# A change to a kernel

A Trainium2 kernel in raw Bass. Each change is traced through the code before it is run; then its result is given, and at the end why.

## The inputs

From the reference program:

~~~python
kernel_name = 'mk_gps_d2_gnn_r16_1d46fa'
~~~

The reference program's inputs, by name, type and shape:

~~~text
x: float32 [3125, 256]
src: int32 [100000]
dst: int32 [100000]
L0_gnn_W_ae: float32 [256, 512]
L0_gnn_b_ae: float32 [512]
L0_gnn_W1: float32 [512, 512]
L0_gnn_b1: float32 [512]
L0_gnn_W2: float32 [512, 256]
L0_gnn_b2: float32 [256]
L0_mix_Wq: float32 [256, 256]
L0_mix_Wkv: float32 [512, 256]
L0_mix_Wproj: float32 [256, 256]
L0_mix_bproj: float32 [256]
L0_ffn_W_gat: float32 [256, 16]
L0_ffn_att_src: float32 [4, 4]
L0_ffn_att_dst: float32 [4, 4]
L0_ffn_b_gat: float32 [16]
L0_ffn_ln_gamma: float32 [16]
L0_ffn_ln_beta: float32 [16]
L0_ffn_W1: float32 [4, 256, 512]
L0_ffn_b1: float32 [4, 512]
L0_ffn_W2: float32 [4, 512, 256]
L0_ffn_b2: float32 [4, 256]
L0_ffn_edge_index: int32 [2, 65536]
L1_gnn_W1: float32 [256, 256]
L1_gnn_W2: float32 [256, 256]
L1_mix_Wqkv: float32 [768, 256]
L1_mix_bqkv: float32 [768]
L1_mix_Wproj: float32 [256, 256]
L1_mix_bproj: float32 [256]
L1_mix_temperature: float32 [1, 8, 1, 1]
L1_ffn_Wr: float32 [256, 8]
L1_ffn_br: float32 [8]
L1_ffn_W1: float32 [8, 256, 256]
L1_ffn_b1: float32 [8, 256]
L1_ffn_g1: float32 [8, 256]
L1_ffn_be1: float32 [8, 256]
L1_ffn_m1: float32 [8, 256]
L1_ffn_v1: float32 [8, 256]
L1_ffn_W2: float32 [8, 256, 256]
L1_ffn_b2: float32 [8, 256]
L1_ffn_g2: float32 [8, 256]
L1_ffn_be2: float32 [8, 256]
L1_ffn_m2: float32 [8, 256]
L1_ffn_v2: float32 [8, 256]
L1_ffn_Wo: float32 [8, 256, 256]
L1_ffn_bo: float32 [8, 256]
~~~

## The kernel

This version passes the check below. Parts that the changes do not touch are left out, as marked.

~~~python
from contextlib import ExitStack, contextmanager
import concourse.bass as bass
from concourse import mybir
ALU = mybir.AluOpType
ACT = mybir.ActivationFunctionType
F32 = mybir.dt.float32
F32R = mybir.dt.float32r
BF16 = mybir.dt.bfloat16
FP16 = mybir.dt.float16
I32 = mybir.dt.int32
I16 = mybir.dt.int16
AX = mybir.AxisListType
RMAX = bass.bass_isa.ReduceOp.max
ds = bass.ds
N = 3125
C = 256
T = 25
P = N // T
G = 5
TG = T // G
# ... lines 21 to 27 left out
GW = T * 25
HEADS = 8
DH = C // HEADS
LN_EPS = 1e-5
# ... lines 32 to 34 left out
EXPERTS0 = 4
EW = 544
ELIST = 128 * EW
OWN = N // 125
SLOTS = 128
LISTROWS = ELIST // SLOTS + 125 + 1
# ... lines 41 to 43 left out
PIECE = 16
PIECES = EW // PIECE
FIVE = 5
# ... lines 47 to 52 left out
GAT = 24
ACCS = 20
BIG = 1.0e30
MIDS = 9
HROW = 16
TIERS = -(-T // MIDS)
TURNED = 96
GPIECE = 8
# ... lines 61 to 65 left out
X = DH + 1
def graph_kernel(nc, a, out):
    with ExitStack() as top:
        part_sems = []
        def sem(name):
            part_sems.append(nc.alloc_semaphore(name=name))
            return part_sems[-1]
# ... lines 73 to 76 left out
        def keep(name, shape, dt=F32):
            return top.enter_context(nc.sbuf_tensor(name, shape, dt))
        def dram(name, shape, dt=F32):
            return nc.dram_tensor(name, shape, dt, kind="Internal").ap()
        ps = top.enter_context(nc.psum_tensor("ps", [128, 8, 512], F32))
# ... lines 82 to 88 left out
        node_table = dram("node_table", (N, GAT))
        key_rows = dram("key_rows", (TURNED, 128), FP16)
# ... lines 91 to 97 stand in the diff
        dinv = keep("dinv", [P, T])
# ... lines 99 to 102 left out
        norm_stats = keep("norm_stats", [P, T, 6])
# ... lines 104 to 108 left out
        class Steps:
            def __init__(self, eng, finished):
                self.eng, self.sem, self.base, self.n = eng, finished, 0, 0
            def __call__(self, ins, by_itself=False):
                self.n += 1
                ins.then_inc(self.sem, 1)
# ... lines 115 to 118 left out
            def late(self, ins, behind):
                self.n += 1
                ins.then_inc(self.sem, 1)
# ... lines 122 to 135 left out
        def alone(eng, signal, value):
            eng.wait_ge(signal, value)
            eng.sem_inc(waits_met, 1)
# ... lines 139 to 154 left out
            def _(pool):
                nc.gpsimd.memset(ident[:], 0.0).then_inc(const_made, 1)
                nc.gpsimd.memset(ones[:], 1.0).then_inc(const_made, 1)
                pool.wait_ge(const_made, 2)
                nc.gpsimd.affine_select(out=ident[:], in_=ident[:], compare_op=ALU.not_equal, fill=1.0, base=0,
                                        pattern=[[-1, 128]], channel_multiplier=1).then_inc(const_made, 1)
                pool.wait_ge(const_made, 3)
# ... lines 162 to 168 left out
        with ExitStack() as phase:
            def s(name, shape, dt=F32):
                return phase.enter_context(nc.sbuf_tensor(name, shape, dt))
# ... lines 172 to 179 left out
                def q(name, shape, dt=F32):
                    return prep.enter_context(nc.sbuf_tensor(name, shape, dt))
# ... lines 182 to 286 left out
                def _(pe):
                    for kind, edge_rows in enumerate((own_in_rows, local_in_rows, val_in_rows)):
                        pe.wait_ge(owned, kind + 1)
                        for i, (b, n) in enumerate(ROW_BLOCKS):
                            last = nc.tensor.transpose(psflat[:, kind * 1024 + b:kind * 1024 + b + n],
                                                       edge_rows[0:n, i, :], ident[0:n, 0:n])
                        last.then_inc(turned, 1)
# ... lines 294 to 369 left out
            with ExitStack() as build, nc.Block() as block:
                def q(name, shape, dt=F32):
                    return build.enter_context(nc.sbuf_tensor(name, shape, dt))
# ... lines 373 to 397 left out
                SUM_BANK = (0, 2, 4, 0, 2)
                SUM_BACK = (2, 2, 5, 3, 3)
                @block.gpsimd
                def _(pool):
                    pool.wait_ge(most_ready, 2)
                    nc.gpsimd.partition_all_reduce(deg_all[:], deg_most[:], 128, RMAX).then_inc(most_reduced, 1)
# ... lines 404 to 570 left out
            def q(name, shape, dt=F32):
                return sorting.enter_context(nc.sbuf_tensor(name, shape, dt))
# ... lines 573 to 636 left out
            routed = sem("routed")
# ... lines 638 to 961 left out
            def __init__(self, tag, stack, width=C):
                self.width = width
                self.whole = stack.enter_context(nc.sbuf_tensor(f"{tag}_u", [P, T, width], F32))
                self.thirds = stack.enter_context(nc.sbuf_tensor(f"{tag}_u_thirds", [P, T, 3, width], BF16))
# ... lines 966 to 982 left out
                def s(name, shape, dt=F32):
                    return phase.enter_context(nc.sbuf_tensor(f"{tag}_{name}", shape, dt))
# ... lines 985 to 1106 left out
            def __init__(self, tag, near):
                self.near = near
                self.landed = [sem(f"{tag}_adj_landed{b}") for b in range(len(near))]
# ... lines 1110 to 1112 left out
        def aggregate_feed(tag, phase, parts, ahead, given=()):
# ... lines 1114 to 1245 left out
        with ExitStack() as layer:
# ... lines 1247 to 1249 left out
            with ExitStack() as conv:
                near = [conv.enter_context(nc.sbuf_tensor(f"near0_{b}", [128, WIDE], F32)) for b in range(2)]
# ... lines 1252 to 1260 left out
                    def s(name, shape, dt=F32):
                        return phase.enter_context(nc.sbuf_tensor(name, shape, dt))
# ... lines 1263 to 1273 left out
                    def _(sp):
                        with nc.allow_non_contiguous_dma(reason="biases as columns"):
                            load_all(sp, ((b1[:], column_chunks("L0_gnn_b1")), (w2[:], weight(a["L0_gnn_W2"]))), landed)
                        ahead_b.load(sp)
# ... lines 1278 to 1333 left out
                    def _(pe):
                        tensor(pe, begin(pe))
# ... lines 1336 to 1367 left out
                    def s(name, shape, dt=F32):
                        return phase.enter_context(nc.sbuf_tensor(name, shape, dt))
# ... lines 1370 to 1394 left out
                    def _(sp):
                        load_all(sp, ((wq[:], weight(a["L0_mix_WqT"])), (wkv[:], weight(a["L0_mix_WkvT"]))), landed)
# ... lines 1397 to 1485 left out
                    def s(name, shape, dt=F32):
                        return phase.enter_context(nc.sbuf_tensor(name, shape, dt))
# ... lines 1488 to 1502 left out
                    def _(sp):
                        load_all(sp, ((wproj[:], weight(a["L0_mix_WprojT"])), (bproj[:], rows("L0_mix_bproj", P))), landed)
# ... lines 1505 to 1558 left out
        gates = keep("gates", [P, T, EXPERTS0])
        with ExitStack() as layer:
# ... lines 1561 to 1564 left out
            gat_affine = layer.enter_context(nc.sbuf_tensor("gat_affine", [128, 3, 16], F32))
# ... lines 1566 to 1572 left out
                def s(name, shape, dt=F32):
                    return phase.enter_context(nc.sbuf_tensor(name, shape, dt))
# ... lines 1575 to 1657 left out
            with ExitStack() as routed:
                sums_got = routed.enter_context(nc.sbuf_tensor("sums_got", [128, OWN, ACCS], F32))
                with ExitStack() as phase, nc.Block() as block:
                    def s(name, shape, dt=F32):
                        return phase.enter_context(nc.sbuf_tensor(name, shape, dt))
# ... lines 1663 to 1667 left out
                    over = s("over", [128, 1])
# ... lines 1669 to 1691 stand in the diff
                    b2_parts = s("eb2_parts", [3, EXPERTS0 * C], BF16)
                    parts_ones = s("parts_ones0", [3, P], BF16)
                    b2_landed = sem("exp0_b2")
                    b2_ready = sem("exp0_b2_parts")
# ... lines 1696 to 1716 stand in the diff
                    got = [sem(f"att_got{q}") for q in range(4)]
# ... lines 1718 to 1727 left out
                    exp_out = sem("att_exp_out")
                    dve_step = sem("att_dve")
                    out_ready = sem("att_out_ready")
                    out_stored = sem("att_out_stored")
                    ends_ready = sem("att_ends")
                    ends_got = sem("att_ends_got")
# ... lines 1734 to 1758 left out
                    def make_hot(dve, b, two, i):
# ... lines 1760 to 1764 left out
                        ins.then_inc(hot_made, 1)
                    def pick_bank(i, k, many):
                        return ps[:, 5 + (i * PICKS + k) % 2, 0:many * MIDS * HROW]
                    def choose(dve, step, b, q, two, i):
                        for k, (first, many) in enumerate(TRIPLES):
                            at = ds((two * 2 + i) * GPIECE + first, many)
                            alone(dve, gathered, two * (2 * PICKS) + ((b * GPIECES + i) * PICKS + k + 1 + 2 * PICKS))
                            step(nc.vector.tensor_tensor(
                                chosen[:, 0:many, :, :],
                                pick_bank(i, k, many).rearrange("p (s c m) -> p s c m", m=MIDS, c=HROW),
                                mid_mask[:, at, :].unsqueeze(2).to_broadcast([128, many, HROW, MIDS]), ALU.mult))
# ... lines 1776 to 1782 stand in the diff
                            make_hot(dve, b, 0, i)
# ... lines 1784 to 1787 left out
                        for i in range(2):
# ... lines 1789 to 1795 stand in the diff
                                                         ALU.mult))
                            step(nc.vector.tensor_reduce(fetched[q][:, 0:TURNED, HROW + 4 * side:HROW + 4 * side + 4],
                                                         prod.rearrange("p n (h e) -> p n h e", e=4), AX.X, ALU.add))
                    def sum_up(dve, step, b, q, rows_got):
# ... lines 1800 to 1808 left out
                        for h in range(4):
                            step(nc.vector.tensor_tensor(dst_in[:, h, :], fetched[q][:, :, 20 + h], first_edge[:], ALU.mult))
                        for h in range(4):
# ... lines 1812 to 1830 stand in the diff
                            step(nc.vector.tensor_tensor(
                                terms[:, 4 * h:4 * h + 4, :], terms[:, 4 * h:4 * h + 4, :],
                                weight_in[:, h:h + 1, :].to_broadcast([128, 4, SLOTS]), ALU.mult))
                        for n in range(ACCS):
                            h = n // 4 if n < 16 else n - 16
                            term = terms[:, n, :] if n < 16 else weight_in[:, h, :]
                            step(nc.vector.tensor_tensor_scan(sums[:, n, 1:SLOTS + 1], decay[:, h, :], term,
                                                              sums[:, n, 0:1], ALU.mult, ALU.add))
                        step(nc.vector.tensor_copy(sums[:, :, 0:1], sums[:, :, SLOTS:SLOTS + 1]))
# ... lines 1840 to 1853 stand in the diff
                        decode(dve, step, 0, 0)
# ... lines 1855 to 1875 left out
                        dve.wait_ge(made, 2)
# ... lines 1877 to 1882 stand in the diff
                                sum_up(dve, step, i * 2 + q, q, i * (16 * SLOTS) + 16 * SLOTS)
                                decode(dve, step, i * 2 + (q + 2), q)
                                ask(dve, step)
                        step(nc.vector.scalar_tensor_tensor(ends[:], start2[:].to_broadcast([128, OWN]), float(SLOTS), ends2[:],
# ... lines 1887 to 1892 stand in the diff
                            alone(pool, rows_ready, n + 1)
                            pool.indirect_dma_start(out=listed[:], out_offset=None, in_=list2,
                                                    in_offset=bass.IndirectOffsetOnAxis(ap=row_i[:, 0:1], axis=0),
                                                    bounds_check=LISTROWS - 1, oob_is_err=False).then_inc(list_got, 16)
                        def store(b):
# ... lines 1898 to 1904 stand in the diff
                            for j in range(first, stop):
                                pool.indirect_dma_start(
                                    out=fetched[q][:, j, :], out_offset=None, in_=node_table,
                                    in_offset=bass.IndirectOffsetOnAxis(ap=src_idx[:, q, j:j + 1], axis=0),
                                    bounds_check=N - 1, oob_is_err=False).then_inc(got[q], 16)
# ... lines 1910 to 1913 left out
                        earlier = pool.value_load(block_pairs[0:1, 1:2], min_val=1, max_val=LISTROWS)
# ... lines 1915 to 1937 left out
                        for d in range(OWN):
                            pool.indirect_dma_start(out=sums_got[:, d, :], out_offset=None, in_=sums_flat,
                                                    in_offset=bass.IndirectOffsetOnAxis(ap=end_i[:, d:d + 1], axis=0),
                                                    bounds_check=LIST2 - 1, oob_is_err=False).then_inc(ends_got, 16)
                        pool.wait_ge(ends_got, 16 * OWN)
# ... lines 1943 to 1946 left out
                    rows_y = s("rows_y", [P, TG, C])
                    Y_BANK, Y_BACK = (2, 3, 4, 2, 3), (2, 2, 5, 3, 3)
                    b1_landed = sem("exp0_b1")
                    w_used = sem("exp0_w_used")
                    piece_done = sem("exp0_piece")
                    piece_out = sem("exp0_piece_out")
                    rows_done = sem("exp0_rows")
                    rows_out = sem("exp0_rows_out")
                    rows_stored = [sem(f"exp0_stored{j}") for j in range(TG)]
                    @block.sync
                    def _(sp):
                        def load(e):
# ... lines 1959 to 1967 left out
                        def store_rows(e, start, stop):
                            with sp.Fori(start, stop) as g:
                                for j in range(TG):
                                    t = g * TG + j
                                    alone(sp, rows_out, t + (e * T + TG + 1))
                                    sp.dma_start(expert_rows[ds(t * P, P), e, :], rows_y[:, j, :]
                                                 ).then_inc(rows_stored[j], 16)
                        def spread_keys(b):
                            alone(sp, key_out, b + 2)
# ... lines 1977 to 1983 stand in the diff
# ... lines 1984 to 1991 left out
# ... lines 1992 to 2003 stand in the diff
# ... lines 2004 to 2026 left out
                        def turn_key(b):
                            alone(pe, key_ready, b + 1)
                            alone(pe, key_out, b + 1)
                            nc.tensor.transpose(ps[0:TURNED, 7, 0:128], key_f[:], ident[:]).then_inc(key_back, 1)
# ... lines 2031 to 2068 left out
                    @block.scalar
# ... lines 2070 to 2077 stand in the diff
                            act.sem_inc(rows_stored[j], 16)
                        act.wait_ge(b1_landed, 16)
                        def expert(e, start, stop):
                            with act.Fori(start, stop) as g:
                                piece = 0
                                for first, n in HALVES:
                                    for m in range(4):
                                        alone(act, piece_done, g * 8 + (e * (8 * G) + piece + 1))
                                        nc.scalar.activation(hT[:, m, first:first + n], ps[:, piece % 2, 0:n], ACT.Gelu,
# ... lines 2087 to 2096 stand in the diff
                            nc.scalar.activation(key_turned[:], ps[0:TURNED, 7, 0:128], ACT.Copy).then_inc(key_out, 1)
# ... lines 2098 to 2105 left out
                        earlier = act.value_load(block_pairs[0:1, 1:2], min_val=1, max_val=LISTROWS)
# ... lines 2107 to 2110 left out
                        weigh(earlier * 2)
# ... lines 2112 to 2234 stand in the diff
            near = [scaled.enter_context(nc.sbuf_tensor(f"near1_{b}", [128, WIDE], F32)) for b in range(2)]
# ... lines 2236 to 2240 left out
            with ExitStack() as conv:
                aggT = conv.enter_context(nc.sbuf_tensor("aggT1", [128, 2, N], F32))
                aggregate_parts_and_transpose("agg1a", parts, aggT, ahead_a)
                with ExitStack() as phase, nc.Block() as block:
                    def s(name, shape, dt=F32):
                        return phase.enter_context(nc.sbuf_tensor(name, shape, dt))
# ... lines 2247 to 2251 left out
                    dve_step = sem("mlp1_dve")
# ... lines 2253 to 2255 left out
                    rows_out = sem("mlp1_rows_out")
                    @block.sync
                    def _(sp):
                        load_all(sp, ((w1[:], weight(a["L1_gnn_W1"])), (w2[:], weight(a["L1_gnn_W2"]))), landed)
                        ahead_b.load(sp)
# ... lines 2261 to 2305 left out
                def _(pe):
                    tensor(pe, begin(pe))
# ... lines 2308 to 2321 left out
            with ExitStack() as mix:
                HALF = DH // 2
                MAIN = HEADS * HALF * DH
                PRODUCTS = MAIN + HEADS * 2 * DH
# ... lines 2326 to 2340 left out
                    def s(name, shape, dt=F32):
                        return phase.enter_context(nc.sbuf_tensor(name, shape, dt))
# ... lines 2343 to 2579 left out
                with ExitStack() as phase, nc.Block() as block:
                    def s(name, shape, dt=F32):
                        return phase.enter_context(nc.sbuf_tensor(name, shape, dt))
# ... lines 2583 to 2598 left out
                    Y_BACK = (2, 2, 5, 3, 3)
# ... lines 2600 to 2693 left out
                    def s(name, shape, dt=F32):
                        return phase.enter_context(nc.sbuf_tensor(name, shape, dt))
# ... lines 2696 to 2707 left out
                    def _(sp):
                        load_all(sp, ((wproj[:], weight(a["L1_mix_WprojT"])), (bproj[:], rows("L1_mix_bproj", P))), landed)
# ... lines 2710 to 2789 left out
                def s(name, shape, dt=F32):
                    return phase.enter_context(nc.sbuf_tensor(name, shape, dt))
# ... lines 2792 to 2808 left out
                def _(sp):
                    for buf, name in zip(f_first, ("W1", "W2", "Wo")):
                        sp.dma_start(buf[:], weight(a[f"L1_ffn_{name}"][0, :, :])).then_inc(w_landed[0], 16)
                    sp.dma_start(bo[:].rearrange("p e c -> p (e c)"),
                                 a["L1_ffn_bo"].rearrange("e c -> (e c)").partition_broadcast(P)).then_inc(bo_landed, 16)
# ... lines 2814 to 2861 left out
                    def of_node(v):
                        return v.unsqueeze(2).to_broadcast([P, T, EXPERTS1])
# ... lines 2864 to 2871 left out
                def s(name, shape, dt=F32):
                    return phase.enter_context(nc.sbuf_tensor(name, shape, dt))
                w1, w2, wo = ([first, s(f"{n}_1", [128, 2, C])] for n, first in zip(("f1", "f2", "fo"), f_first))
                out_stored = sem("out_stored")
# ... lines 2876 to 2996 left out
~~~

## The check

Each version is built for the chip and then run in the instruction-level simulator with its race detector on. The run must end, and the outputs must be finite and agree with the reference within bounds. A version can fail by a data race, a semaphore race, a deadlock, NaN or inf, wrong values, a read of memory that it has not written, or a refusal by the build. The simulator fills memory that was never written with NaN and refuses most reads of bytes that still belong to an earlier tile.

## Change 1, to the kernel above

~~~diff
--- before.py
+++ after.py
@@ -91,7 +91,7 @@
         edge_sums = dram("edge_sums", (LISTROWS, SLOTS * ACCS))
         gates_dram = dram("gates_dram", (N, EXPERTS0))
         xn_spill = dram("xn_spill", (128, 2, N))
-        expert_rows = dram("expert_rows", (N, EXPERTS0, C))
+        expert_rows = dram("expert_rows", (N, EXPERTS0 - 1, C))
         xres = keep("xres", [P, T, C])
         ident = keep("ident", [128, 128])
         ones = keep("ones", [128, 128])
@@ -1669,23 +1669,37 @@
                     block_f = s("block_f", [128, 1])
                     block_g = s("block_g", [128, 1])
                     listed = s("listed", [128, SLOTS], I32)
+                    class Room:
+                        def __init__(self, name, words):
+                            self.whole, self.at = s(name, [128, words]), 0
+                        def take(self, n):
+                            self.at += n
+                            return self.whole[:, self.at - n:self.at]
+                        def take3(self, n, c):
+                            return self.take(n * c).rearrange("p (n c) -> p n c", c=c)
+                    last_room = Room("last_rows", 2 * SLOTS * GAT + TURNED * MIDS)
+                    rows_room = Room("rows_room", SLOTS * GAT + TURNED * 128 // 2 + TIERS * GPIECE * 128
+                                     + ACCS * (2 * SLOTS + 1) + 4 * (5 * SLOTS + 2))
+                    last_rows = last_room.whole[0:P, 0:T * C].rearrange("p (t c) -> p t c", c=C)
+                    rows_in = rows_room.whole[0:P, 0:T * (EXPERTS0 - 1) * C].rearrange("p (t e c) -> p t e c",
+                                                                                      e=EXPERTS0 - 1, c=C)
                     src_idx = s("src_idx", [128, 4, SLOTS], I32)
                     first_i = s("first_i", [128, 4, SLOTS], I32)
-                    fetched_whole = [s(f"fetched{q}", [128, SLOTS, GAT]) for q in range(3)]
+                    fetched = [(last_room, last_room, rows_room)[q].take3(SLOTS, GAT) for q in range(3)]
                     src_f = s("gat_src_f", [128, TURNED])
                     tile_f = s("gat_tile_f", [128, TURNED])
                     low_f = s("gat_low_f", [128, TURNED])
                     tier_f = s("gat_tier_f", [128, TURNED])
                     key_f = s("gat_key_f", [128, TURNED])
                     mids = s("gat_mids", [128, 2, TURNED])
-                    mid_mask = s("mid_mask", [128, TURNED, MIDS])
+                    mid_mask = last_room.take3(TURNED, MIDS)
                     mid_iota = s("mid_iota", [128, MIDS])
                     tier_iota = s("tier_iota", [128, TIERS])
                     key_turned = s("key_turned", [TURNED, 128], FP16)
-                    keys = s("gat_keys", [128, TURNED * 128], FP16)
-                    fetched = [whole[:] for whole in fetched_whole]
+                    keys = rows_room.take(TURNED * 128 // 2).bitcast(FP16)
                     fetched.append(keys[:, 0:2 * SLOTS * GAT].bitcast(F32).rearrange("p (n c) -> p n c", c=GAT))
-                    src_hot = [s(f"src_hot{i}", [128, TIERS, GPIECE * 128], BF16) for i in range(2)]
+                    src_hot = [rows_room.take(TIERS * GPIECE * 128 // 2).bitcast(BF16).rearrange("p (t n) -> p t n", t=TIERS)
+                               for i in range(2)]
                     chosen = s("gat_chosen", [128, 3, HROW, MIDS])
                     att_all = s("att_all", [128, 2, HROW])
                     att_landed = sem("att_all_landed")
@@ -1696,21 +1710,39 @@
                     same = s("same", [128, SLOTS])
                     head_bias = s("head_bias", [128, SLOTS])
                     first_edge = s("first_edge", [128, SLOTS])
-                    dst_in = s("dst_in", [128, 4, SLOTS])
-                    dst_score = s("dst_score", [128, 4, SLOTS + 1])
+                    dst_in = rows_room.take3(4, SLOTS)
+                    dst_score = rows_room.take3(4, SLOTS + 1)
                     score = dst_in
-                    leaky = s("leaky", [128, 4, SLOTS])
-                    peak = s("peak", [128, 4, SLOTS + 1])
-                    gap = s("gap", [128, 4, SLOTS])
+                    leaky = rows_room.take3(4, SLOTS)
+                    peak = rows_room.take3(4, SLOTS + 1)
+                    gap = rows_room.take3(4, SLOTS)
                     decay = gap
                     weight_in = leaky
-                    sums = s("gsums", [128, ACCS, SLOTS + 1])
-                    sums_out = s("sums_out", [128, SLOTS, ACCS])
+                    sums = rows_room.take3(ACCS, SLOTS + 1)
+                    sums_out = rows_room.take3(SLOTS, ACCS)
                     b2_room = sums_out[0:3].rearrange("p n c -> p (n c)")
                     b2 = b2_room[:, 0:EXPERTS0 * C]
                     b2_part = b2_room[:, EXPERTS0 * C:EXPERTS0 * C * 3 // 2].bitcast(BF16)
                     ends = s("ends", [128, OWN])
                     end_i = s("end_i", [128, OWN], I32)
+                    spare_words = last_room.whole[:, T * C:]
+                    den, rden, marks, rank, odds = (spare_words[:, i * 4 * OWN:(i + 1) * 4 * OWN].rearrange("p (d h) -> p d h", h=4)
+                                                    for i in range(5))
+                    mean, gvar, gstd, ahead = (spare_words[:, (20 + i) * OWN:(21 + i) * OWN] for i in range(4))
+                    feat, dev = (v[:].rearrange("p q n -> p (q n)")[:, 0:OWN * 16].bitcast(F32).rearrange("p (d c) -> p d c", c=16)
+                                 for v in (src_idx, first_i))
+                    best = s("g_top", [128, OWN])
+                    own_gates = s("own_gates", [128, OWN, 4])
+                    rows_landed = [sem(f"mixed_landed{g}") for g in range(G)]
+                    picks_over = sem("att_picks_over")
+                    sums_over = sem("att_sums_over")
+                    var_ready = sem("gates_var")
+                    std_ready = sem("gates_std")
+                    marks_ready = sem("gates_marks")
+                    odds_ready = sem("gates_odds")
+                    gates_ready = sem("gates_ready")
+                    gates_out = sem("gates_out")
+                    gates_in = sem("gates_in")
                     rows_ready = sem("att_rows")
                     list_got = sem("att_list")
                     idx_ready = sem("att_idx")
@@ -1776,7 +1808,7 @@
                             dve.sem_inc(chosen_out, 1)
                             step(nc.vector.tensor_reduce(fetched[q][:, at, 0:HROW], chosen[:, 0:many, :, :], AX.X, ALU.add))
                     def fetch(dve, step, b, q):
-                        step(nc.vector.tensor_tensor(mid_mask[:], mids[:, q, :].unsqueeze(2).to_broadcast([128, TURNED, MIDS]),
+                        step(nc.vector.tensor_tensor(mid_mask, mids[:, q, :].unsqueeze(2).to_broadcast([128, TURNED, MIDS]),
                                                      mid_iota[:].unsqueeze(1).to_broadcast([128, TURNED, MIDS]), ALU.is_equal))
                         alone(dve, keys_landed, b * 16 + 16)
                         for i in range(2):
@@ -1789,7 +1821,7 @@
                             choose(dve, step, b, q, GPIECES // 2 - 1, i)
                         dve.wait_ge(att_landed, 32)
                         for side in range(2):
-                            prod = src_hot[side][:].rearrange("p t n -> p (t n)")[:, 0:2 * TURNED * HROW].bitcast(F32
+                            prod = src_hot[side].rearrange("p t n -> p (t n)")[:, 0:2 * TURNED * HROW].bitcast(F32
                                                              ).rearrange("p (n c) -> p n c", c=HROW)
                             step(nc.vector.tensor_tensor(prod, fetched[q][:, 0:TURNED, 0:HROW],
                                                          att_all[:, side:side + 1, :].to_broadcast([128, TURNED, HROW]),
@@ -1812,19 +1844,19 @@
                             step(nc.vector.tensor_tensor_scan(dst_score[:, h, 1:SLOTS + 1], same[:], dst_in[:, h, :],
                                                               dst_score[:, h, 0:1], ALU.mult, ALU.add))
                         step(nc.vector.tensor_copy(dst_score[:, :, 0:1], dst_score[:, :, SLOTS:SLOTS + 1]))
-                        step(nc.vector.tensor_tensor(score[:], fetched[q][:, :, 16:20].rearrange("p n h -> p h n"),
+                        step(nc.vector.tensor_tensor(score, fetched[q][:, :, 16:20].rearrange("p n h -> p h n"),
                                                      dst_score[:, :, 1:SLOTS + 1], ALU.add))
-                        step(nc.vector.scalar_tensor_tensor(leaky[:], score[:], 0.2, score[:], ALU.mult, ALU.max))
+                        step(nc.vector.scalar_tensor_tensor(leaky, score, 0.2, score, ALU.mult, ALU.max))
                         for h in range(4):
                             step(nc.vector.tensor_tensor_scan(peak[:, h, 1:SLOTS + 1], head_bias[:], leaky[:, h, :],
                                                               peak[:, h, 0:1], ALU.add, ALU.max))
-                        step(nc.vector.tensor_tensor(gap[:], peak[:, :, 0:SLOTS], peak[:, :, 1:SLOTS + 1], ALU.subtract))
-                        step(nc.vector.tensor_scalar(gap[:], gap[:], 0.0, None, ALU.min))
-                        step(nc.vector.tensor_tensor(leaky[:], leaky[:], peak[:, :, 1:SLOTS + 1], ALU.subtract))
+                        step(nc.vector.tensor_tensor(gap, peak[:, :, 0:SLOTS], peak[:, :, 1:SLOTS + 1], ALU.subtract))
+                        step(nc.vector.tensor_scalar(gap, gap, 0.0, None, ALU.min))
+                        step(nc.vector.tensor_tensor(leaky, leaky, peak[:, :, 1:SLOTS + 1], ALU.subtract))
                         step(nc.vector.tensor_copy(peak[:, :, 0:1], peak[:, :, SLOTS:SLOTS + 1]))
                         dve.sem_inc(exp_in, 1)
                         dve.wait_ge(exp_out, b * 2 + 2)
-                        step(nc.vector.tensor_tensor(decay[:], decay[:], same[:].unsqueeze(1).to_broadcast([128, 4, SLOTS]),
+                        step(nc.vector.tensor_tensor(decay, decay, same[:].unsqueeze(1).to_broadcast([128, 4, SLOTS]),
                                                      ALU.mult))
                         terms = fetched[q][:, :, 0:16].rearrange("p n e -> p e n")
                         for h in range(4):
@@ -1840,14 +1872,14 @@
                         if not isinstance(b, int) or b > 0:
                             dve.wait_ge(out_stored, b * 16)
                         step(nc.vector.tensor_copy(row_out_i[:], row_out_f[:]))
-                        step(nc.vector.tensor_copy(sums_out[:], sums[:, :, 1:SLOTS + 1].rearrange("p n s -> p s n")))
+                        step(nc.vector.tensor_copy(sums_out, sums[:, :, 1:SLOTS + 1].rearrange("p n s -> p s n")))
                         dve.sem_inc(out_ready, 1)
                     @block.vector
                     def _(dve):
                         step = Steps(dve, dve_step)
                         def clear(*fills):
                             for buf, v in fills:
-                                step(nc.vector.memset(buf[:], v))
+                                step(nc.vector.memset(buf if isinstance(buf, bass.AP) else buf[:], v))
                         clear((block_f, 0.0), (block_g, 0.0))
                         ask(dve, step)
                         clear((dst_score, 0.0), (peak, -BIG))
@@ -1877,6 +1909,7 @@
                         for b in range(2):
                             fetch(dve, step, b, b)
                             sum_up(dve, step, b, b, 16 * (SLOTS - TURNED))
+                        dve.sem_inc(picks_over, 1)
                         earlier = dve.value_load(block_pairs[0:1, 1:2], min_val=1, max_val=LISTROWS)
                         with step.loop(earlier, 122) as i:
                             for q in range(2, 4):
@@ -1887,6 +1920,71 @@
                                                             ALU.mult, ALU.add))
                         step(nc.vector.tensor_scalar(end_i[:], ends[:], -1.0, 0.0, ALU.add, ALU.max))
                         dve.sem_inc(ends_ready, 1)
+                        def of_node(v, n):
+                            return v.unsqueeze(2).to_broadcast([128, OWN, n])
+                        def of_feature(i):
+                            return gat_affine[:, i:i + 1, :].to_broadcast([128, OWN, 16])
+                        dve.wait_ge(out_stored, earlier * 32 + 32)
+                        dve.sem_inc(sums_over, 1)
+                        dve.wait_ge(ends_got, 16 * OWN)
+                        dve.wait_ge(affine_landed, 48)
+                        step(nc.vector.tensor_scalar(den, sums_got[:, :, 16:20], 1e-16, None, ALU.add))
+                        step(nc.vector.reciprocal(rden, den))
+                        for h in range(4):
+                            step(nc.vector.tensor_tensor(feat[:, :, 4 * h:4 * h + 4], sums_got[:, :, 4 * h:4 * h + 4],
+                                                         of_node(rden[:, :, h], 4), ALU.mult))
+                        step(nc.vector.tensor_tensor(feat, feat, of_feature(0), ALU.add))
+                        step(nc.vector.tensor_reduce(mean, feat, AX.X, ALU.add))
+                        step(nc.vector.tensor_scalar(mean, mean, 1.0 / 16, None, ALU.mult))
+                        step(nc.vector.tensor_tensor(feat, feat, of_node(mean, 16), ALU.subtract))
+                        step(nc.vector.tensor_tensor(dev, feat, feat, ALU.mult))
+                        step(nc.vector.tensor_reduce(gvar, dev, AX.X, ALU.add))
+                        step(nc.vector.tensor_scalar(gvar, gvar, 1.0 / 16, LN_EPS, ALU.mult, ALU.add))
+                        dve.sem_inc(var_ready, 1)
+                        dve.wait_ge(std_ready, 1)
+                        step(nc.vector.reciprocal(gvar, gstd))
+                        step(nc.vector.tensor_tensor(feat, feat, of_node(gvar, 16), ALU.mult))
+                        step(nc.vector.tensor_tensor(feat, feat, of_feature(1), ALU.mult))
+                        step(nc.vector.tensor_tensor(feat, feat, of_feature(2), ALU.add))
+                        step(nc.vector.tensor_reduce(marks, feat.rearrange("p d (h e) -> p d e h", e=4), AX.X, ALU.add))
+                        step(nc.vector.tensor_scalar(marks, marks, 0.25, None, ALU.mult))
+                        for e in range(4):
+                            step(nc.vector.memset(rank[:, :, e], 3.0 - e))
+                        for f in range(4):
+                            for e in range(f + 1, 4):
+                                step(nc.vector.tensor_tensor(ahead, marks[:, :, f], marks[:, :, e], ALU.is_ge))
+                                step(nc.vector.tensor_tensor(rank[:, :, e], rank[:, :, e], ahead, ALU.add))
+                                step(nc.vector.tensor_tensor(rank[:, :, f], rank[:, :, f], ahead, ALU.subtract))
+                        step(nc.vector.tensor_reduce(best[:], marks, AX.X, ALU.max))
+                        step(nc.vector.tensor_tensor(odds, marks, of_node(best[:], 4), ALU.subtract))
+                        dve.sem_inc(marks_ready, 1)
+                        dve.wait_ge(odds_ready, 1)
+                        step(nc.vector.tensor_scalar(rank, rank, 2.0, None, ALU.is_lt))
+                        step(nc.vector.tensor_tensor(odds, odds, rank, ALU.mult))
+                        step(nc.vector.tensor_reduce(best[:], odds, AX.X, ALU.add))
+                        step(nc.vector.reciprocal(mean, best[:]))
+                        step(nc.vector.tensor_tensor(own_gates[:], odds, of_node(mean, 4), ALU.mult))
+                        dve.sem_inc(gates_ready, 1)
+                        dve.wait_ge(gates_in, 16)
+                        for g in range(G):
+                            dve.wait_ge(rows_landed[g], 16 * TG)
+                            for e in range(EXPERTS0 - 1):
+                                for j in range(TG):
+                                    t = g * TG + j
+                                    ins = nc.vector.scalar_tensor_tensor(
+                                        xres[:, t, :], rows_in[:, t, e, :], gates[:, t, e:e + 1], xres[:, t, :],
+                                        ALU.mult, ALU.add)
+                                step(ins)
+                        for g in range(G):
+                            for j in range(TG):
+                                t = g * TG + j
+                                dve.wait_ge(rows_out, TG + (EXPERTS0 - 1) * T + t + 1)
+                                ins = nc.vector.scalar_tensor_tensor(
+                                    xres[:, t, :], last_rows[:, t, :], gates[:, t, EXPERTS0 - 1:EXPERTS0], xres[:, t, :],
+                                    ALU.mult, ALU.add)
+                            step(ins)
+                            for j in range(TG):
+                                nc.vector.bn_stats(norm_stats[:, g * TG + j, :], xres[:, g * TG + j, :])
                     @block.gpsimd
                     def _(pool):
                         def look_up_row(n):
@@ -1898,7 +1996,7 @@
                             alone(pool, out_ready, b + 1)
                             pool.indirect_dma_start(out=edge_sums,
                                                     out_offset=bass.IndirectOffsetOnAxis(ap=row_out_i[:, 0:1], axis=0),
-                                                    in_=sums_out[:].rearrange("p s n -> p (s n)"), in_offset=None,
+                                                    in_=sums_out.rearrange("p s n -> p (s n)"), in_offset=None,
                                                     bounds_check=LISTROWS - 1, oob_is_err=False).then_inc(out_stored, 16)
                         def gather_rows(b, q, first, stop):
                             alone(pool, idx_ready, b + 1)
@@ -1977,7 +2075,7 @@
                             sp.dma_start(key_rows, key_turned[:]).then_inc(key_stored, 16)
                             alone(sp, key_stored, b * 16 + 32)
                             alone(sp, hot_made, b * GPIECES + 1)
-                            sp.dma_start(keys[:], key_rows.rearrange("s o -> (s o)").partition_broadcast(128)
+                            sp.dma_start(keys, key_rows.rearrange("s o -> (s o)").partition_broadcast(128)
                                          ).then_inc(keys_landed, 16)
                             alone(sp, keys_landed, b * 16 + 16)
                         sp.sem_inc(key_stored, 16)
@@ -1992,12 +2090,23 @@
                         store_rows(1, 0, G)
                         sp.wait_ge(w_used, 2)
                         load(3)
-                        for e in range(2, EXPERTS0):
-                            store_rows(e, 0, G)
+                        store_rows(2, 0, G)
                         for i in range(2):
                             sp.wait_ge(w_landed[i], 32 * EXPERTS0 // 2)
                         for j in range(TG):
-                            sp.wait_ge(rows_stored[j], 16 * (EXPERTS0 * G + 1))
+                            sp.wait_ge(rows_stored[j], 16 * ((EXPERTS0 - 1) * G + 1))
+                        sp.wait_ge(sums_over, 1)
+                        for t in range(T):
+                            sp.dma_start(rows_in[:, t, :, :], expert_rows[t * P:(t + 1) * P, :, :]
+                                         ).then_inc(rows_landed[t // TG], 16)
+                        sp.wait_ge(gates_ready, 1)
+                        sp.dma_start(gates_dram.rearrange("(p d) e -> p (d e)", d=OWN),
+                                     own_gates[0:N // OWN, :, :].rearrange("p d e -> p (d e)")).then_inc(gates_out, 16)
+                        sp.wait_ge(gates_out, 16)
+                        sp.dma_start(gates[:], gates_dram.rearrange("(t p) e -> p t e", p=P)).then_inc(gates_in, 16)
+                        sp.wait_ge(gates_in, 16)
+                        for g in range(G):
+                            sp.wait_ge(rows_landed[g], 16 * TG)
                     @block.tensor
                     def _(pe):
                         def expert(e, i, start, stop):
@@ -2070,8 +2179,8 @@
                     def _(act):
                         def weigh(b):
                             alone(act, exp_in, b + 1)
-                            nc.scalar.activation(decay[:], gap[:], ACT.Exp).then_inc(exp_out, 1)
-                            nc.scalar.activation(weight_in[:], leaky[:], ACT.Exp).then_inc(exp_out, 1)
+                            nc.scalar.activation(decay, gap, ACT.Exp).then_inc(exp_out, 1)
+                            nc.scalar.activation(weight_in, leaky, ACT.Exp).then_inc(exp_out, 1)
                         act.sem_inc(piece_out, 2)
                         act.sem_inc(rows_out, TG)
                         for j in range(TG):
@@ -2087,10 +2196,13 @@
                                                              bias=b1[:, e:e + 1, m]).then_inc(piece_out, 1)
                                         piece += 1
                                 for j in range(TG):
-                                    alone(act, rows_stored[j], g * 16 + (e * (16 * G) + 16))
+                                    if e < EXPERTS0 - 1:
+                                        alone(act, rows_stored[j], g * 16 + (e * (16 * G) + 16))
+                                        y = rows_y[:, j, :]
+                                    else:
+                                        y = last_rows[:, ds(g * TG + j, 1), :].rearrange("p t c -> p (t c)")
                                     alone(act, rows_done, g * TG + (e * T + j + 1))
-                                    nc.scalar.activation(rows_y[:, j, :], ps[0:P, Y_BANK[j], 0:C],
-                                                         ACT.Copy).then_inc(rows_out, 1)
+                                    nc.scalar.activation(y, ps[0:P, Y_BANK[j], 0:C], ACT.Copy).then_inc(rows_out, 1)
                         def keep_key(b):
                             alone(act, key_back, b + 2)
                             alone(act, key_stored, b * 16 + 16)
@@ -2112,123 +2224,14 @@
                         expert(1, 2, G)
                         expert(2, 0, G)
                         weigh(earlier * 2 + 1)
-                        expert(3, 0, G)
-                rows_in = routed.enter_context(nc.sbuf_tensor("rows_in", [P, T, EXPERTS0, C], F32))
-                rows_landed = [sem(f"mixed_landed{g}") for g in range(G)]
-                with ExitStack() as own, nc.Block() as gates_block:
-                    def q(name, shape, dt=F32):
-                        return own.enter_context(nc.sbuf_tensor(name, shape, dt))
-                    affine = gat_affine
-                    den = q("g_den", [128, OWN, 4])
-                    rden = q("g_rden", [128, OWN, 4])
-                    feat = q("g_feat", [128, OWN, 16])
-                    dev = q("g_dev", [128, OWN, 16])
-                    mean = q("g_mean", [128, OWN])
-                    gvar = q("g_var", [128, OWN])
-                    gstd = q("g_std", [128, OWN])
-                    marks = q("g_marks", [128, OWN, 4])
-                    rank = q("g_rank", [128, OWN, 4])
-                    ahead = q("g_ahead", [128, OWN])
-                    best = q("g_top", [128, OWN])
-                    odds = q("g_odds", [128, OWN, 4])
-                    own_gates = q("own_gates", [128, OWN, 4])
-                    dve_step = sem("gates_dve")
-                    var_ready = sem("gates_var")
-                    std_ready = sem("gates_std")
-                    marks_ready = sem("gates_marks")
-                    odds_ready = sem("gates_odds")
-                    gates_ready = sem("gates_ready")
-                    gates_out = sem("gates_out")
-                    gates_in = sem("gates_in")
-                    @gates_block.sync
-                    def _(sp):
-                        sp.wait_ge(gates_ready, 1)
-                        sp.dma_start(gates_dram.rearrange("(p d) e -> p (d e)", d=OWN),
-                                     own_gates[0:N // OWN, :, :].rearrange("p d e -> p (d e)")).then_inc(gates_out, 16)
-                        sp.wait_ge(gates_out, 16)
-                        sp.dma_start(gates[:], gates_dram.rearrange("(t p) e -> p t e", p=P)).then_inc(gates_in, 16)
-                        sp.wait_ge(gates_in, 16)
-                    @gates_block.scalar
-                    def _(act):
-                        def read_rows(start, stop):
-                            for t in range(start, stop):
-                                act.dma_start(rows_in[:, t, :, :], expert_rows[t * P:(t + 1) * P, :, :]
-                                              ).then_inc(rows_landed[t // TG], 16)
-                        read_rows(0, 4)
+                        act.wait_ge(picks_over, 1)
+                        expert(3, 0, 3)
                         act.wait_ge(var_ready, 1)
-                        nc.scalar.activation(gstd[:], gvar[:], ACT.Sqrt).then_inc(std_ready, 1)
-                        read_rows(4, 6)
+                        nc.scalar.activation(gstd, gvar, ACT.Sqrt).then_inc(std_ready, 1)
+                        expert(3, 3, 4)
                         act.wait_ge(marks_ready, 1)
-                        nc.scalar.activation(odds[:], odds[:], ACT.Exp).then_inc(odds_ready, 1)
-                        read_rows(6, 3 * TG)
-                    @gates_block.vector
-                    def _(dve):
-                        step = Steps(dve, dve_step)
-                        def of_node(v, n):
-                            return v.unsqueeze(2).to_broadcast([128, OWN, n])
-                        def of_feature(i):
-                            return affine[:, i:i + 1, :].to_broadcast([128, OWN, 16])
-                        dve.wait_ge(affine_landed, 48)
-                        step(nc.vector.tensor_scalar(den[:], sums_got[:, :, 16:20], 1e-16, None, ALU.add))
-                        step(nc.vector.reciprocal(rden[:], den[:]))
-                        for h in range(4):
-                            step(nc.vector.tensor_tensor(feat[:, :, 4 * h:4 * h + 4], sums_got[:, :, 4 * h:4 * h + 4],
-                                                         of_node(rden[:, :, h], 4), ALU.mult))
-                        step(nc.vector.tensor_tensor(feat[:], feat[:], of_feature(0), ALU.add))
-                        step(nc.vector.tensor_reduce(mean[:], feat[:], AX.X, ALU.add))
-                        step(nc.vector.tensor_scalar(mean[:], mean[:], 1.0 / 16, None, ALU.mult))
-                        step(nc.vector.tensor_tensor(feat[:], feat[:], of_node(mean[:], 16), ALU.subtract))
-                        step(nc.vector.tensor_tensor(dev[:], feat[:], feat[:], ALU.mult))
-                        step(nc.vector.tensor_reduce(gvar[:], dev[:], AX.X, ALU.add))
-                        step(nc.vector.tensor_scalar(gvar[:], gvar[:], 1.0 / 16, LN_EPS, ALU.mult, ALU.add))
-                        dve.sem_inc(var_ready, 1)
-                        dve.wait_ge(std_ready, 1)
-                        step(nc.vector.reciprocal(gvar[:], gstd[:]))
-                        step(nc.vector.tensor_tensor(feat[:], feat[:], of_node(gvar[:], 16), ALU.mult))
-                        step(nc.vector.tensor_tensor(feat[:], feat[:], of_feature(1), ALU.mult))
-                        step(nc.vector.tensor_tensor(feat[:], feat[:], of_feature(2), ALU.add))
-                        step(nc.vector.tensor_reduce(marks[:], feat[:].rearrange("p d (h e) -> p d e h", e=4), AX.X, ALU.add))
-                        step(nc.vector.tensor_scalar(marks[:], marks[:], 0.25, None, ALU.mult))
-                        for e in range(4):
-                            step(nc.vector.memset(rank[:, :, e], 3.0 - e))
-                        for f in range(4):
-                            for e in range(f + 1, 4):
-                                step(nc.vector.tensor_tensor(ahead[:], marks[:, :, f], marks[:, :, e], ALU.is_ge))
-                                step(nc.vector.tensor_tensor(rank[:, :, e], rank[:, :, e], ahead[:], ALU.add))
-                                step(nc.vector.tensor_tensor(rank[:, :, f], rank[:, :, f], ahead[:], ALU.subtract))
-                        step(nc.vector.tensor_reduce(best[:], marks[:], AX.X, ALU.max))
-                        step(nc.vector.tensor_tensor(odds[:], marks[:], of_node(best[:], 4), ALU.subtract))
-                        dve.sem_inc(marks_ready, 1)
-                        dve.wait_ge(odds_ready, 1)
-                        step(nc.vector.tensor_scalar(rank[:], rank[:], 2.0, None, ALU.is_lt))
-                        step(nc.vector.tensor_tensor(odds[:], odds[:], rank[:], ALU.mult))
-                        step(nc.vector.tensor_reduce(best[:], odds[:], AX.X, ALU.add))
-                        step(nc.vector.reciprocal(mean[:], best[:]))
-                        step(nc.vector.tensor_tensor(own_gates[:], odds[:], of_node(mean[:], 4), ALU.mult))
-                        dve.sem_inc(gates_ready, 1)
-                with nc.Block() as block:
-                    mix_step = sem("mixed_step")
-                    @block.sync
-                    def _(sp):
-                        for t in range(3 * TG, T):
-                            sp.dma_start(rows_in[:, t, :, :], expert_rows[t * P:(t + 1) * P, :, :]
-                                         ).then_inc(rows_landed[t // TG], 16)
-                        for g in range(G):
-                            sp.wait_ge(rows_landed[g], 16 * TG)
-                    @block.vector
-                    def _(dve):
-                        step = Steps(dve, mix_step)
-                        for g in range(G):
-                            dve.wait_ge(rows_landed[g], 16 * TG)
-                            for e in range(EXPERTS0):
-                                for j in range(TG):
-                                    t = g * TG + j
-                                    ins = nc.vector.scalar_tensor_tensor(
-                                        xres[:, t, :], rows_in[:, t, e, :], gates[:, t, e:e + 1], xres[:, t, :],
-                                        ALU.mult, ALU.add)
-                                step(ins)
-                            for j in range(TG):
-                                nc.vector.bn_stats(norm_stats[:, g * TG + j, :], xres[:, g * TG + j, :])
+                        nc.scalar.activation(odds, odds, ACT.Exp).then_inc(odds_ready, 1)
+                        expert(3, 4, G)
         end_part()
         with ExitStack() as layer:
             scaled = ExitStack()
~~~

### Trace

1. Inventory, in diff order.
 - `expert_rows` shrinks to three experts.
 - `Room` makes `last_room` and `rows_room`. The fetched buffers, `mid_mask`, `keys`, `src_hot`, the score buffers, `sums` and `sums_out` become views, over which lie `last_rows`, `rows_in`, and the gate scratch in `spare_words`. `feat` and `dev` lie over `src_idx` and `first_i`.
 - New semaphores are `picks_over` and `sums_over`; the gate semaphores move up.
 - `[:]` is dropped from operands, and `clear` accepts an AP.
 - DVE gains `picks_over`, the gate arithmetic and the mixing.
 - SP drops the expert 3 store and gains the `rows_in` loads and gate traffic.
 - ACT writes expert 3 into `last_rows` and does Sqrt and Exp between group ranges.
 - Two later blocks and their buffers go.

2. Does `last_room` hold its views? It has 2·128·24 + 96·9 = 6144 + 864 = 7008 words. `fetched[0]` is 0–3071, `fetched[1]` 3072–6143, `mid_mask` 6144–7007. `last_rows` is 25·256 = 6400 words, so it covers both fetched buffers and 256 words of `mid_mask`. `spare_words` is 608 words; five views of 100 and four of 25 take 600. They fit and do not touch `last_rows`.

3. Does `rows_room` hold its views? `TIERS` is 3. The terms are 3072 + 6144 + 3072 + 20·257 = 5140 + 4·642 = 2568, in all 19996. The takes are 3072 (`fetched[2]`), 6144 (`keys`), 2·1536, 512 + 516 + 512 + 516 + 512 = 2568, 2580 and 2560: again 19996. `rows_in` is 25·3·256 = 19200. `b2_room` needs 1536 of 2560 words, and `feat` needs 400 of 512. The views are exact.

4. SBUF total: the rooms hold the same words as the tensors they replace. `best` and `own_gates` add 125 words, 500 bytes. The large later `rows_in` of 102400 bytes per partition goes. The total cannot be formed here; growth is small.

5. Can ACT overwrite `fetched[0]`, `fetched[1]` or `mid_mask` while in use? ACT runs `act.wait_ge(picks_over, 1)` before `expert(3, 0, 3)`. DVE increments it after fetch and sum for b = 0 and 1. The partial gathers are waited with `16 * (SLOTS - TURNED)` = 512. The loop uses q = 2 and 3 only, whose buffers are in `rows_room`. The increment is a sequencer operation, so it needs completed producers: the preceding work is stepped, and `sum_up` already hands `sums_out` over with the same step-then-`sem_inc` form. The body of `Steps.__call__` is partly left out. On the printed lines this place is ordered.

6. Can `rows_in` DMAs land on live bytes of `rows_room`? SP waits `sums_over`. DVE gives it after `dve.wait_ge(out_stored, earlier * 32 + 32)`. Blocks 0 and 1 give two stores; each trip gives two more. For earlier = 1 there are 4 stores, 64, and the wait is 64; for earlier = 10, 22 stores, 352, and the wait is 352. All sources in `sums_out` have been read. ACT's exponentials are covered by `exp_out` waits in `sum_up`.

7. Do prefetched gathers remain in flight into `fetched[2]` and `fetched[3]`? The last trip decodes blocks 2·earlier+2 and +3, while the summing waits count only earlier·2048 per q. Whether Pool issues those gathers, and where it waits for them, is in left-out lines 1915–1937. The printed lines show no extra gather, so this remains a risk, as does `feat` over `src_idx`.

8. Expert 3 counts. ACT starts `rows_out` at `TG` = 5, and three experts bring 75. DVE waits 5 + 75 + t + 1: 81 for t = 0, 93 for t = 12, 105 for t = 24. ACT copies in the same order, each increment attached to its activation. Each `last_rows` slot is written once, so no reuse wait is needed.

9. Stores and loads of `expert_rows`. `rows_stored[j]` starts at 16 and gets 3·5·16 = 240, so the SP wait of 16·16 = 256 is met exactly. Each t then loads [125, 3, 256]; five loads give 80 on `rows_landed[g]`, equal to 16·TG. The DRAM read after write is ordered by completion.

10. Is there a cycle? ACT finishes groups 0–2 of expert 3, then waits `var_ready`. DVE reaches that through `out_stored` and `ends_got`, from Pool after `ends_ready`; no printed part of that chain needs ACT's later groups. DVE then waits `std_ready` and `odds_ready`, which ACT gives before group 3 and before group 4. SP passes `sums_over` before `gates_ready`; DVE gives them in that order. DVE waits `rows_out` only after the gates, when ACT waits on nothing from DVE except through PE. `weigh(earlier*2+1)` precedes the `picks_over` wait, whose increment comes earlier on DVE. No cycle appears.

11. Gate scratch: the first writes of `den` and so on hit old `mid_mask` words on the same engine, long after stepped reads. `gstd` is written by ACT before `reciprocal(gvar, gstd)`, closed by `std_ready`. `odds` goes DVE, ACT, DVE, by `marks_ready` and `odds_ready`. `rank` is memset in all four columns before use. `feat` columns 0–15 are all filled by four heads. `affine_landed` 48 is kept.

12. Removed blocks and mixing. The block boundary had ordered the gate table against the mix; now `dve.wait_ge(gates_in, 16)` does. xres gets experts 0–2 in steps per e, then expert 3 after all groups, then `bn_stats` following `step(ins)`. The per-node addition order over experts stays 0, 1, 2, 3, so values agree.

13. Operand rules. The ACT destination `last_rows[:, ds(g * TG + j, 1), :]` flattens one row of 256, partitions 0–124, dim 0 stepping one row. PSUM is the source, as before. The two DVE SBUF inputs both start in quadrant 0. The bitcasts keep word sizes: 6144 fp32 words become 12288 fp16, and 1536 become 3072 bf16 = 3·1024. `sums_out[0:3]` is a legal AP slice. `clear` passes `dst_score` and `peak` as APs.

14. Weighing: space, counts and order close on printed lines. The riskiest access is the `rows_in` DMA over `rows_room`, closed for the stores by `dve.wait_ge(out_stored, earlier * 32 + 32)` and `sp.wait_ge(sums_over, 1)`; a hidden trailing gather that nothing shows complete would make it a data race. The forecast is a pass.

Verdict before the run: it passes the check (chance of passing: 68 in 100).

### Result

The version deadlocked.

~~~text
DeadlockException: Deadlock detected!
simulate(): machine quiescent with 10 timeline(s) still parked — deadlock:
  The program has branches, so an instruction said to be still to come may never run.
  Core 0: DVE is stuck at I-10264 (TensorScalarPtr, kernel.py:1982): proj0_rows_out (Sem231) is 0 and must be >= 81. Everything found on this core that adds to it has run; DVE I-7852 (TensorTensor, kernel.py:1551) is the last in program order.
  Core 0: SP is stuck at I-13838 (EventSemaphore): barrier_Pool_Activation_PE_DVE_SP_release (Sem97) is 0 and must be >= 1. PL I-13841 (EventSemaphore, just before kernel.py:74) would add 4, but comes 1 instruction after I-13840, where PL is stuck; 11 more instructions would add to it.
  Core 0: PE is stuck at I-13834 (EventSemaphore): barrier_Pool_Activation_PE_DVE_SP_release (Sem97) is 0 and must be >= 1. PL I-13841 (EventSemaphore, just before kernel.py:74) would add 4, but comes 1 instruction after I-13840, where PL is stuck; 11 more instructions would add to it.
  Core 0: PL is stuck at I-13840 (EventSemaphore, jus
~~~

## Trying a fix

DVE's line says that I-10264 waits for `proj0_rows_out`, which is 0, to reach 81. Recounted, 81 is TG + 3 * T + t + 1 = 5 + 75 + 0 + 1, the first expert 3 wait. The intended semaphore is `exp0_rows_out`, but `rows_out = sem("exp0_rows_out")` stands after the vector and gpsimd functions. The name reported shows that the vector body was emitted while `rows_out` still meant the projection phase's semaphore. The added `dve.wait_ge(rows_out, ...)` set this off. SP and PE wait on a barrier release from PL; the text is cut within PL's line. The assignment must precede `@block.vector`; moving it supplies one semaphore to every user, whereas a second one would need another increment. The other semaphores used by the added DVE lines, where printed, are assigned earlier.

~~~diff
--- before.py
+++ after.py
@@ -1736,4 +1736,5 @@
                     rows_landed = [sem(f"mixed_landed{g}") for g in range(G)]
                     picks_over = sem("att_picks_over")
+                    rows_out = sem("exp0_rows_out")
                     sums_over = sem("att_sums_over")
                     var_ready = sem("gates_var")
@@ -2050,5 +2051,4 @@
                     piece_out = sem("exp0_piece_out")
                     rows_done = sem("exp0_rows")
-                    rows_out = sem("exp0_rows_out")
                     rows_stored = [sem(f"exp0_stored{j}") for j in range(TG)]
                     @block.sync
~~~

DVE and ACT now name the same semaphore: ACT brings it to 5 + 75 before expert 3 and adds one per activation, so the waits from 81 to 105 can all be met. No allocation is added. The stall came after the `rows_in` groups were mixed, so those loads had landed. The reads of `last_rows`, the final `bn_stats` and the later phases are newly reached and could show a hidden race, but their printed order holds. Chance of passing: 86 in 100.

The patched version passed the check.

The run confirms that one semaphore for ACT and DVE lets every expert 3 wait be met, and that the reads and phases behind it pass the simulator; the patched version was not run on a chip. The patch cures the fault: it moves one binding, gives up no overlap and no part of the change. Its two hunks are one move, and neither was tested alone.

## Why change 1 failed

The rule, from code order and the reported name: a block body uses the semaphore that its name holds when the body is traced, not one bound further down. Before the change no printed DVE line of this phase waited on `rows_out`, and its printed users in the scalar and sync blocks stand below the binding. A chip would hang too: the emitted wait needs 81 and no remaining instruction raises that semaphore (not run).

The trace in hindsight. Step 8 went wrong: "ACT starts `rows_out` at `TG` = 5, and three experts bring 75." The count of 81 is right, but both engines were assumed to mean the same semaphore, and no step looked up where the name is bound. The printed kernel places `rows_out = sem("exp0_rows_out")` below `rows_y` and `Y_BANK`, after the vector and Pool blocks and shortly before `@block.sync`. Semaphores that those two blocks use, such as `got` and `exp_out`, are made above them. That layout showed a use above its binding.

Step 10 repeated the assumption in "DVE waits `rows_out` only after the gates". Its search for cycles could not find a wait without a live producer. Step 14's pass follows from both.

The sums in steps 2, 3, 6 and 9 recount correctly. Step 7's trailing gathers were left open; the patched version has the same lines, and its run reported no race there.

To carry over. When a change adds a wait on a semaphore, or an increment of one, to an engine block, check that the binding meant stands above that block; a reused name such as `rows_out` can still hold an earlier phase's semaphore.
